# A change to a kernel

A Trainium2 kernel in raw Bass. Each change is traced through the code before it is run; then its result is given, and at the end why.

## The inputs

From the reference program:

~~~python
kernel_name = 'mk_xattn_seq_d4_seqx_r4_a7ee6d'
~~~

The reference program's inputs, by name, type and shape:

~~~text
x: float32 [16, 100, 256]
ctx_1024: float32 [16, 361, 256]
mask_BxS2_bf1: bool [16, 361]
L0_xattn_wq: float32 [256, 256]
L0_xattn_bq: float32 [256]
L0_xattn_wk: float32 [256, 256]
L0_xattn_bk: float32 [256]
L0_xattn_wv: float32 [256, 256]
L0_xattn_bv: float32 [256]
L0_xattn_wo: float32 [256, 256]
L0_xattn_bo: float32 [256]
L0_xattn_ln1_g: float32 [256]
L0_xattn_ln1_b: float32 [256]
L0_xattn_ln2_g: float32 [256]
L0_xattn_ln2_b: float32 [256]
L0_xattn_w1: float32 [256, 1024]
L0_xattn_b1: float32 [1024]
L0_xattn_w2: float32 [1024, 256]
L0_xattn_b2: float32 [256]
L1_xattn_wq: float32 [256, 1024]
L1_xattn_wk: float32 [256, 1024]
L1_xattn_wv: float32 [256, 1024]
L1_xattn_wo: float32 [1024, 256]
L1_xattn_norm_w: float32 [256]
L2_xattn_Wq: float32 [256, 1024]
L2_xattn_Wk: float32 [256, 1024]
L2_xattn_Wv: float32 [256, 1024]
L2_xattn_Wo: float32 [1024, 256]
L2_xattn_ln_gamma: float32 [256]
L2_xattn_ln_beta: float32 [256]
L3_xattn_Wq: float32 [256, 256]
L3_xattn_bq: float32 [256]
L3_xattn_Wk: float32 [256, 256]
L3_xattn_bk: float32 [256]
L3_xattn_Wv: float32 [256, 256]
L3_xattn_bv: float32 [256]
L3_xattn_Wo: float32 [256, 256]
L3_xattn_bo: float32 [256]
L3_xattn_gq: float32 [256]
L3_xattn_betaq: float32 [256]
L3_xattn_gkv: float32 [256]
L3_xattn_betakv: float32 [256]
~~~

## The kernel

This version passes the check below. Parts that the changes do not touch are left out, as marked.

~~~python
import concourse.bass as bass
from concourse import mybir
from contextlib import ExitStack
fp32 = mybir.dt.float32
f32r = mybir.dt.float32r
u8 = mybir.dt.uint8
ALU = mybir.AluOpType
ACT = mybir.ActivationFunctionType
AX = mybir.AxisListType
B, SQ, SK, E, H = 16, 100, 361, 256, 16
KE = E // 128
KV_TILES = -(-SK // 128)
KV_ROWS = [min(128, SK - 128 * t) for t in range(KV_TILES)]
SKP = 128 * KV_TILES
SKE = SK + SK % 2
PAIRS = B // 2
FF = 4 * E
NEG = 1.0e9
C_ID, C_COS, C_SIN, C_NEG = 0, 128, 128 + SKE, 128 + 2 * SKE
C_FILL, C_OWN = C_NEG + 1, C_NEG + 1 + SQ
C_END = C_OWN + 4
VEC_COLS, VEC_END = {}, 0
# ... lines 23 to 34 stand in the diff
        def sb(name, shape, dt=fp32):
            return stack.enter_context(nc.sbuf_tensor(name, shape, dt))
        def ps(name, shape):
            return stack.enter_context(nc.psum_tensor(name, shape, fp32))
        def sem(name):
            return stack.enter_context(nc.semaphore(name))
        X = sb("X", [SQ, B, E])
        CON = sb("CON", [128, C_END])
# ... lines 43 to 49 stand in the diff
        MX = sb("MX", [SQ, 2, H])
        DEN = sb("DEN", [SQ, 2, H])
        RDEN = sb("RDEN", [SQ, H])
        BN = sb("BN", [128, 6, 6])
        MV = sb("MV", [128, 6, 2])
        VE = sb("VE", [128, 6])
        EV = sb("EV", [128, 6])
        SQV = sb("SQV", [128, 6])
        RS = sb("RS", [128, 6])
        HALF = sb("HALF", [128, 6])
        BIAS = sb("BIAS", [128, 8])
        GQ = sb("GQ", [128, KE])
        strips_dram = nc.dram_tensor("strips", (2, 4, 32, 4, SKE), fp32, kind="Internal").ap()
        kept_dram = nc.dram_tensor("kept", (B, 2, 128, KE, SK), fp32, kind="Internal").ap()
        PJ = [ps(f"PJ{n}", [128, 512]) for n in range(2)]
        PSB = ps("PS", [128, 4, 512])
        PPB = ps("PP", [128, 2, 512])
        PS_ = [PSB[:, n, :] for n in range(2)]
        PO = [PSB[:, 2 + n, :] for n in range(2)]
        PP = [PPB[:, n, :] for n in range(2)]
        def col(name, k=0):
            c = VEC_COLS[name] + k
            return VEC[:, c:c + 1]
        PHASES = ["L0", "ffn", "wide", "L3"]
        names = ["L0", "ffn", "L1", "L2", "L3"]
        w_in = {n: [sem(f"{n}_w{c}_in") for c in range(3)] for n in names}
        wo_in = {n: sem(f"{n}_wo_in") for n in names}
        def raw(c, n):
            return W_RAW[:, c, 0:KE * n].rearrange("p (k n) -> p k n", k=KE)
        def load_weights(eng, n):
            if n == "ffn":
                eng.dma_start(raw(0, FF), a["L0_xattn_w1"].rearrange("(k p) n -> p k n", p=128)).then_inc(w_in[n][0], 16)
# ... lines 82 to 84 left out
            for c, which in enumerate("kvq"):
                eng.dma_start(raw(c, width), a[up + which].rearrange("(k p) n -> p k n", p=128)).then_inc(w_in[n][c], 16)
        def load_output_weights(eng, n):
            if n == "ffn":
                src = a["L0_xattn_w2"]
            elif n in ("L1", "L2"):
                src = a["L1_xattn_wo" if n == "L1" else "L2_xattn_Wo"]
            else:
                eng.dma_start(WO[:, 0:KE * E].rearrange("p (k n) -> p k n", k=KE),
                              a[n + ("_xattn_wo" if n == "L0" else "_xattn_Wo")].rearrange("(k p) n -> p k n", p=128)).then_inc(wo_in[n], 16)
                return
            eng.dma_start(WO[:, :].rearrange("p (t n) -> p t n", t=8),
                          src.rearrange("(t p) n -> p t n", p=128)).then_inc(wo_in[n], 16)
        def load_context(eng, n, slot, s_in):
            eng.dma_start(C[:, slot, 0:2, :], a["ctx_1024"][n, 0:256, :].rearrange("(t p) f -> p t f", p=128)).then_inc(s_in[slot], 16)
            eng.dma_start(C[0:KV_ROWS[2], slot, 2, :], a["ctx_1024"][n, 256:SK, :]).then_inc(s_in[slot], 16)
        s_c = [sem(f"context{n}_in") for n in range(2)]
# ... lines 102 to 108 stand in the diff
                load_weights(eng, "L0")
            @block.scalar
            def _(eng):
                eng.dma_start(CON[:, :], consts).then_inc(s_con, 16)
                eng.dma_start(VEC[:, :], a["vectors"]).then_inc(s_vec, 16)
            @block.vector
# ... lines 115 to 123 stand in the diff
              "k_high", "k_low", "q_high", "q_low", "x_high", "x_low", "c_high", "c_low", "v_taken", "po_taken", "inverse", "scaled",
              "o_taken", "added", "x_stats", "x_moments", "x_power", "x_rstd", "x_normed", "out_biased",
              "c_stats", "c_moments", "c_power", "c_rstd", "c_normed",
              "gain", "doubled_even", "doubled_odd", "w_high", "w_low", "biased", "bias_scaled", "bias_spread", "bo_made", "ones", "padded")}
        strips_out = [sem(f"narrow_strips{n}_out") for n in range(2)]
        strips_in = [[sem(f"narrow_strips{n}{t}_in") for t in range(2)] for n in range(2)]
        kept_out = [sem(f"narrow_kept{n}_out") for n in range(2)]
        kept_in = [sem(f"narrow_kept{n}_in") for n in range(2)]
# ... lines 132 to 135 left out
        def narrow_layer(nm):
            first = nm == "L0"
            NSLOT = 4
# ... lines 139 to 142 left out
            def local(name, shape, dt=fp32):
                return here.enter_context(nc.sbuf_tensor(f"{nm}_{name}", shape, dt))
            WH, WL = local("WH", [128, 2048], f32r), local("WL", [128, 2048], f32r)
            RAWD = local("RAWD", [128, KE, 512])
# ... lines 147 to 152 left out
            XN = local("XN", [SQ, 2, E])
            XTH, XTL = local("XTH", [128, KE, 2 * SQ], f32r), local("XTL", [128, KE, 2 * SQ], f32r)
            P = local("P", [SQ, 8, SKP])
# ... lines 156 to 158 left out
            OT = local("OT", [128, 2 * KE, SQ])
            BO = local("BO", [SQ, E])
# ... lines 161 to 210 left out
            def taken(key):
# ... lines 212 to 217 left out
            def bank(key):
                return PJ[job_no[key] % 2]
            with nc.Block() as block:
# ... lines 221 to 293 left out
                def _(pe):
                    def begin(key):
                        n = job_no[key]
                        if n >= 2:
                            pe.wait_ge(*taken(order[n - 2]))
                        return PJ[n % 2]
                    def product3(dst, pairs):
                        todo = [x for lh, ll, rh, rl in pairs for x in ((lh, rh), (lh, rl), (ll, rh))]
# ... lines 302 to 337 left out
                    def values(key):
# ... lines 339 to 342 left out
                        for t in ((0, 1) if n == 0 else (2,)):
                            r = KV_ROWS[t]
                            todo = [x for k in range(KE) for lh, ll in [[c[:, s % 2, k, 128 * t:128 * t + r] for c in (CTH2, CTL2)]]
# ... lines 346 to 424 left out
                    def turn(g, i):
                        pe.wait_ge(Z["exped"], 4 * g + 2 * i + 2)
                        if i:
                            pe.wait_ge(Z["unloaded_even"], g + 1)
                        elif g:
                            pe.wait_ge(Z["unloaded_odd"], g)
                        for n in range(2):
                            for t in range(KV_TILES):
                                last = nc.tensor.transpose(PPB[:, n, SQ * t:SQ * t + SQ], P[:, (4 * g + 2 * i + n) % 8, 128 * t:128 * t + 128],
                                                           ident[0:SQ, 0:SQ])
                        last.then_inc(Z["turned"], 1)
# ... lines 436 to 454 left out
                def _(act):
                    def split_high(c):
                        gain = nm + "cg"
# ... lines 458 to 465 left out
                        for k in range(KE):
                            src = RAWD[:, k, :] if c == 2 else raw(c, E)[:, k, :]
# ... lines 468 to 514 left out
                    def exponential(g, j):
# ... lines 516 to 519 left out
                        nc.scalar.activation(P[:, (4 * g + j) % 8, 0:SK], PSB[0:SQ, j, 0:SK], ACT.Exp, bias=MX[:, s % 2, 4 * q + j:4 * q + j + 1],
                                             scale=1.0).then_inc(Z["exped"], 1)
# ... lines 522 to 535 left out
                    for s, q in SLOTS:
                        a_, b_ = jobs_at(s, q)
                        g = NSLOT * s + q
                        turns = 1 <= g <= NSLOT * B
# ... lines 540 to 552 left out
                def _(dve):
                    def split_low(c):
                        dve.wait_ge(Z["w_high"], c + 1)
                        at, n = ((WK, E), (WV, E), (WQ, 512))[c]
                        for k in range(KE):
                            src = RAWD[:, k, :] if c == 2 else raw(c, E)[:, k, :]
# ... lines 559 to 566 left out
                    def biases(key):
                        dve.wait_ge(Z["made"], job_no[key] + 1)
                        at = VEC_COLS[nm + "bk"]
                        nc.vector.tensor_tensor(BIAS[:, :], bank(key)[:, 0:8], VEC[:, at:at + 8], ALU.add).then_inc(Z["biased"], 1)
                        dve.wait_ge(Z["biased"], 1)
                        nc.vector.tensor_copy(OT[:, KE:2 * KE, :], BIAS[:, 2:4].unsqueeze(2).to_broadcast([128, KE, SQ])).then_inc(Z["bias_spread"], 1)
                        nc.vector.tensor_scalar(BIAS[:, 4:8], BIAS[:, 4:8], 0.25, None, ALU.mult).then_inc(Z["bias_scaled"], 1)
                        dve.wait_ge(Z["bias_scaled"], 1)
                    def plain_low(key, lo, hi, src, high, n, low):
                        dve.wait_ge(Z[high], n)
                        nc.vector.tensor_tensor(lo, src, hi.bitcast(fp32), ALU.subtract).then_inc(Z[low], 1)
                    def biased_low(key, lo, hi, src, bias, high, n, low):
                        dve.wait_ge(Z[high], n)
                        nc.vector.scalar_tensor_tensor(out=lo, in0=src, scalar=bias, in1=hi.bitcast(fp32), op0=ALU.add, op1=ALU.subtract).then_inc(Z[low], 1)
                    def normal(key):
                        s = key[1]
                        src = bank(key)[0:SQ, 0:512].rearrange("p (h r) -> p h r", h=H)
                        dve.wait_ge(Z["made"], job_no[key] + 1)
                        nc.vector.reciprocal(RDEN[:, :], src[:, :, 16]).then_inc(Z["inverse"], 1)
# ... lines 586 to 588 left out
                        nc.vector.tensor_tensor(ON[:, :].rearrange("p (h d) -> p h d", h=H), src[:, :, 0:16], RDEN[:, :].unsqueeze(2).to_broadcast([SQ, H, 16]),
                                                ALU.mult).then_inc(Z["scaled"], 1)
                    def finish(key):
# ... lines 592 to 595 left out
                        nc.vector.tensor_tensor(x, bank(key)[0:SQ, 0:E], x, ALU.add).then_inc(Z["added"], 1)
                    def job(key):
# ... lines 598 to 602 left out
                        elif kind == "Q":
                            biased_low(key, QB[:, s // 2 % 2, n, :], QA[:, s // 2 % 2, n, :], bank(key)[:, 0:2 * SQ], BIAS[:, 4 + n:5 + n], "q_high",
                                       2 * s + n + 1, "q_low")
                        elif kind == "C":
                            if s >= 2:
                                dve.wait_ge(kept_out[s % 2], 32 * (s // 2))
                            plain_low(key, CTL2[:, s % 2, n, 0:SK], CTH2[:, s % 2, n, 0:SK], bank(key)[:, 0:SK], "c_high", KE * s + n + 1, "c_low")
                        elif kind == "X":
                            plain_low(key, XTL[:, :, :].rearrange("p k n -> p (k n)"), XTH[:, :, :].rearrange("p k n -> p (k n)"), bank(key)[:, 0:4 * SQ],
                                      "x_high", s // 2 + 1, "x_low")
                        elif kind == "N":
                            normal(key)
                        elif kind == "O":
                            finish(key)
                        elif kind == "B":
# ... lines 618 to 624 stand in the diff
                        s, q = divmod(g, NSLOT)
                        dve.wait_ge(Z["scored"], g + 1)
                        nc.vector.tensor_reduce(MX[:, s % 2, 4 * q + 2 * i:4 * q + 2 * i + 2], PSB[0:SQ, 2 * i:2 * i + 2, 0:SK], AX.X, ALU.max,
                                                negate=True).then_inc(Z["maxed"], 1)
                    def unload(g):
                        dve.wait_ge(Z["turned"], 2 * g + 2)
                        if g >= QUADS:
                            dve.wait_ge(Z["made"], job_no["P", (g - QUADS) // NSLOT, 0] + 1)
                        nc.vector.tensor_copy(pt(g)[:, 2 * KV_TILES * SQ:4 * KV_TILES * SQ].rearrange("p (n c) -> p n c", n=2),
                                              PPB[:, :, 0:KV_TILES * SQ]).then_inc(Z["unloaded_odd"], 1)
                    def context_stats(s, t):
                        if t == 0:
                            dve.wait_ge(s_c[s % 2], 32 * (s // 2 + 1))
                        last = nc.vector.bn_stats(BN[0:KV_ROWS[t], t, :], C[0:KV_ROWS[t], s % 2, t, :])
# ... lines 639 to 658 left out
                    def x_norm(u):
                        dve.wait_ge(Z["x_rstd"], u // 2 + 1)
                        if u:
                            dve.wait_ge(Z["made"], job_no["X", u - 2, 0] + 1)
# ... lines 663 to 671 left out
                    nc.vector.tensor_scalar(GQ[:, :], VEC[:, at:at + KE], 0.25, None, ALU.mult).then_inc(Z["gain"], 1)
# ... lines 673 to 697 left out
                    for s, q in SLOTS:
                        a_, b_ = jobs_at(s, q)
                        g = NSLOT * s + q
                        turns = 1 <= g <= NSLOT * B
# ... lines 702 to 723 left out
                def _(pool):
                    def context_norm(s):
                        pool.wait_ge(Z["c_moments"], s + 1)
                        nc.gpsimd.tensor_scalar(EV[:, 0:KV_TILES], MV[:, 0:KV_TILES, 1], 1e-5, None, ALU.add).then_inc(Z["c_power"], 1)
                        pool.wait_ge(Z["c_power"], s + 1)
                        nc.gpsimd.tensor_tensor(RS[:, 0:KV_TILES], EV[:, 0:KV_TILES], HALF[:, 0:KV_TILES], ALU.pow).then_inc(Z["c_rstd"], 1)
# ... lines 730 to 735 left out
                    def x_rstd(u):
                        pool.wait_ge(Z["x_moments"], u // 2 + 1)
                        nc.gpsimd.tensor_scalar(EV[:, 4:6], MV[:, 4:6, 1], 1e-5, None, ALU.add).then_inc(Z["x_power"], 1)
                        pool.wait_ge(Z["x_power"], u // 2 + 1)
                        nc.gpsimd.tensor_tensor(RS[:, 4:6], EV[:, 4:6], HALF[:, 4:6], ALU.pow).then_inc(Z["x_rstd"], 1)
                    def out_bias(s):
                        pool.wait_ge(Z["x_normed"], s // 2 + 1)
                        if s == 0:
                            pool.wait_ge(Z["bo_made"], 1)
                        nc.gpsimd.tensor_tensor(X[:, s, :], X[:, s, :], BO[:, :], ALU.add).then_inc(Z["out_biased"], 1)
                    nc.gpsimd.memset(P[:, :, SK:SKP], 0.0)
                    for half in (CTH2, CTL2):
                        last = nc.gpsimd.memset(half[:, :, :, SK:SKE].bitcast(fp32), 0.0)
                    last.then_inc(Z["padded"], 1)
                    if first:
                        context_norm(0)
                    x_rstd(0)
                    if first:
                        context_norm(1)
                    x_rstd(2)
                    for s in range(B):
                        if first and s + 2 < B:
                            context_norm(s + 2)
                        if s % 2 and s + 3 < B:
                            x_rstd(s + 3)
                        out_bias(s)
# ... lines 762 to 898 stand in the diff
            NB, NT = 4, 3
            BANKS = [*PJ, PSB[:, 3, :]]
            PO = PSB[:, 2, :]
            WK, WV, WQ = 0, 2048, 4096
            Z = {k: sem("wide_" + k) for k in
                 ("made", "scored", "maxed", "exped", "turned", "unloaded_even", "unloaded_odd", "weighed",
                  "k_high", "k_low", "q_high", "q_low", "x_high", "x_low", "c_high", "c_low", "v_taken",
                  "inverse", "repeated", "spread", "scaled", "added",
# ... lines 907 to 909 left out
            ctx_in = [sem(f"wide_context{n}_in") for n in range(2)]
            mask_in = [sem(f"wide_mask{n}_in") for n in range(2)]
            wo2_in = sem("wide_wo2_in")
            COLS = {"K": WK, "V": WV, "Q": WQ}
            here = ExitStack()
            def local(name, shape, dt=fp32):
                return here.enter_context(nc.sbuf_tensor(f"wide_{name}", shape, dt))
            WH, WL = local("WH", [128, 6144], f32r), local("WL", [128, 6144], f32r)
# ... lines 918 to 921 left out
            T32 = local("T32", [128, NT, SKE])
            SH, AC = local("SH", [128, NB, SKE]), local("AC", [128, NB, SKE])
            COSM, SINM, MF = local("COSM", [128, SKE]), local("SINM", [128, SKE]), local("MF", [128, SKE])
# ... lines 925 to 927 left out
            XN = local("XN", [SQ, 2, E])
            XTH, XTL = local("XTH", [128, KE, 2 * SQ], f32r), local("XTL", [128, KE, 2 * SQ], f32r)
            P = local("P", [SQ, 4, SKP])
            PT = local("PT", [128, 4, KV_TILES * SQ])
            RX = local("RX", [SQ, H // 2 * 64])
            OT = local("OT", [128, 8, SQ])
            Y = local("Y", [SQ, E])
# ... lines 935 to 960 left out
            CHUNKS = [(0, "K", 0, 512), (0, "K", 512, 1024), (0, "Q", 0, 1024), (0, "V", 0, 512), (0, "V", 512, 1024),
# ... lines 962 to 971 left out
            def chunk_of(W, c):
                _, m, n0, n1 = CHUNKS[c]
                return W[:, COLS[m]:COLS[m] + 2048].rearrange("p (k n) -> p k n", k=KE)[:, :, n0:n1]
            def raw_chunk(c):
                _, m, n0, n1 = CHUNKS[c]
# ... lines 977 to 981 left out
            def bank(key):
                return BANKS[job_no[key] % 3]
            def taken(key):
# ... lines 985 to 994 left out
            with nc.Block() as block:
# ... lines 996 to 1023 left out
                def _(pe):
                    def begin(key):
                        n = job_no[key]
                        if n >= 3:
                            pe.wait_ge(*taken(order[n - 3]))
                        return BANKS[n % 3]
                    def product3(dst, pairs):
                        todo = [x for lh, ll, rh, rl in pairs for x in ((lh, rh), (lh, rl), (ll, rh))]
# ... lines 1032 to 1049 left out
                    def query_turn(key):
# ... lines 1051 to 1056 left out
                        for k in range(KE):
                            for v in range(2):
                                src = X[:, s - B + v, :] if rope(s) else XN[:, v, :]
# ... lines 1060 to 1104 left out
                    def turn(g):
                        for i in range(2):
                            pe.wait_ge(Z["exped"], 2 * g + i + 1)
                            if g:
                                pe.wait_ge(Z[("unloaded_even", "unloaded_odd")[i]], g)
                            for t in range(KV_TILES):
                                last = nc.tensor.transpose(PP[i][:, SQ * t:SQ * t + SQ], P[:, (2 * g + i) % 4, 128 * t:128 * t + 128], ident[0:SQ, 0:SQ])
                            last.then_inc(Z["turned"], 1)
# ... lines 1113 to 1147 left out
                def _(act):
# ... lines 1149 to 1210 left out
                    def exponential(g, i):
# ... lines 1212 to 1216 left out
                        nc.scalar.activation(P[:, (2 * g + i) % 4, 0:SK], PS_[i][0:SQ, 0:SK], ACT.Exp, bias=MX[:, s % 2, h:h + 1],
                                             scale=1.0, accum_out=DEN[:, s % 2, h:h + 1]).then_inc(Z["exped"], 1)
# ... lines 1219 to 1223 left out
                    turns = list(turn_no)
# ... lines 1225 to 1258 left out
                def _(dve):
                    def split_low(c):
                        l, m, _, _ = CHUNKS[c]
                        dve.wait_ge(Z["w_high"], c + 1)
                        hi, lo, src = chunk_of(WH, c), chunk_of(WL, c), raw_chunk(c)
                        if l == 0 and m == "Q":
                            for k in range(KE):
                                last = nc.vector.scalar_tensor_tensor(out=lo[:, k], in0=src[:, k], scalar=col("nw", k), in1=hi[:, k].bitcast(fp32),
                                                                      op0=ALU.mult, op1=ALU.subtract)
# ... lines 1268 to 1317 left out
                    def maximum(g):
                        s, p = divmod(g, HP)
                        dve.wait_ge(Z["scored"], g + 1)
                        nc.vector.tensor_reduce(MX[:, s % 2, 2 * p:2 * p + 2], PSB[0:SQ, 0:2, 0:SK], AX.X, ALU.max, negate=True).then_inc(Z["maxed"], 1)
                    def unload(g):
# ... lines 1323 to 1325 left out
                        nc.vector.tensor_copy(PT[:, (2 * g) % 4, :], PP[0][:, 0:KV_TILES * SQ]).then_inc(Z["unloaded_even"], 1)
# ... lines 1327 to 1335 left out
                    def scale(s, r):
                        dve.wait_ge(Z["spread"], 2 * s + r + 1)
                        dve.wait_ge(Z["weighed"], HP * s + 4 * r + 4)
                        o = OT[:, 4 * r:4 * r + 4, :].rearrange("p t q -> p (t q)")
                        nc.vector.tensor_tensor(o, PO[:, 0:4 * SQ], o, ALU.mult).then_inc(Z["scaled"], 1)
                    def finish(key):
                        s = key[1]
                        x = X[:, s % B, :]
                        dve.wait_ge(Z["made"], job_no[key] + 1)
                        nc.vector.tensor_tensor(x, bank(key)[0:SQ, 0:E], x, ALU.add).then_inc(Z["added"], 1)
                    def post_stats(s):
                        dve.wait_ge(Z["added"], s + 1)
                        nc.vector.bn_stats(BN[0:SQ, 3, :], X[:, s - B, :]).then_inc(Z["p_stats"], 1)
# ... lines 1349 to 1360 stand in the diff
                        if v == 1:
                            last.then_inc(Z["x_stats"], 1)
                    def x_moments(s):
                        dve.wait_ge(Z["x_stats"], s // 2 + 1)
                        for v in range(2):
                            last = nc.vector.bn_aggr(MV[0:SQ, 4 + v, :], BN[0:SQ, 4 + v, :])
                        last.then_inc(Z["x_moments"], 1)
                    def x_norm(s):
                        dve.wait_ge(Z["x_rstd"], s // 2 + 1)
                        if s:
                            dve.wait_ge(Z["made"], job_no["X", s - 2, 0] + 1)
                        for v in range(2):
                            last = nc.vector.tensor_scalar(XN[:, v, :], X[:, s + v, :], RS[0:SQ, 4 + v:5 + v], None, ALU.mult)
                        last.then_inc(Z["x_normed"], 1)
                    turns = list(turn_no)
# ... lines 1376 to 1440 left out
                def _(pool):
# ... lines 1442 to 1469 left out
                    def rotate(key):
                        r = turn_no[key]
                        slot, n = r % NB, SKE if key[0] == "K" else 2 * SQ
                        src, ac, sh, c, t = T32[:, r % NT, 0:n], AC[:, slot, 0:n], SH[:, slot, 0:n], COSM[:, :], SINM[:, :]
                        if key[0] == "Q":
                            src, ac, sh = [x.rearrange("p (v q) -> p v q", v=2) for x in (src, ac, sh)]
# ... lines 1476 to 1483 left out
                    turns = list(turn_no)
# ... lines 1485 to 1520 left out
def vectors(a):
    import numpy as np
    out = np.zeros((128, VEC_END), np.float32)
    def tiles(name, src):
        v = np.asarray(a[src]).reshape(-1, 128)
        for k in range(v.shape[0]):
            out[:, VEC_COLS[name] + k] = v[k]
    for p, names in (("L0", ("ln1_g", "ln1_b", "ln1_g", "ln1_b")), ("L3", ("gkv", "betakv", "gq", "betaq"))):
        for v, src in zip(("cg", "cb", "xg", "xb"), names):
            tiles(p + v, f"{p}_xattn_{src}")
        tiles(p + "bk", f"{p}_xattn_bk")
        tiles(p + "bv", f"{p}_xattn_bv")
# ... lines 1533 to 1539 stand in the diff
    import numpy as np
    import concourse.bacc as bacc
    from concourse.bass_utils import run_bass_kernel_spmd
    nc = bacc.Bacc("TRN2", target_bir_lowering=False, num_devices=1, dynamic_dma_scratch_size=2048)
    arrays, args = {}, {}
    for name, value in inputs.items():
        v = np.ascontiguousarray(value)
# ... lines 1547 to 1561 left out
~~~

## The check

Each version is built for the chip and then run in the instruction-level simulator with its race detector on. The run must end, and the outputs must be finite and agree with the reference within bounds. A version can fail by a data race, a semaphore race, a deadlock, NaN or inf, wrong values, a read of memory that it has not written, or a refusal by the build. The simulator fills memory that was never written with NaN and refuses most reads of bytes that still belong to an earlier tile.

## Change 1, to the kernel above

~~~diff
--- before.py
+++ after.py
@@ -23,12 +23,8 @@
 for _p in ("L0", "L3"):
     for _v, _n in (("cg", KE), ("cb", KE), ("xg", KE), ("xb", KE), ("bk", KE), ("bv", KE), ("bq", 4)):
         VEC_COLS[_p + _v], VEC_END = VEC_END, VEC_END + _n
-for _v, _n in (("g2", KE), ("b2n", KE), ("b1", FF // 128), ("nw", KE)):
+for _v, _n in (("g2", KE), ("b2n", KE), ("b1", FF // 128), ("b2", KE), ("nw", KE)):
     VEC_COLS[_v], VEC_END = VEC_END, VEC_END + _n
-PASSED = []
-def wait_apart(eng, s, value):
-    eng.wait_ge(s, value)
-    eng.sem_inc(PASSED[0], 1)
 def build(nc, a, consts, out):
     stack = ExitStack()
     with stack:
@@ -43,7 +39,7 @@
         ident = CON[:, C_ID:C_ID + 128]
         cos, sin = CON[:, C_COS:C_COS + SKE], CON[:, C_SIN:C_SIN + SKE]
         VEC = sb("VEC", [128, VEC_END])
-        ROWS = sb("ROWS", [SQ, 5, E])
+        ROWS = sb("ROWS", [SQ, 4, E])
         W_RAW = sb("W_RAW", [128, 3, 2048])
         WO = sb("WO", [128, 2048])
         C = sb("C", [128, 2, KV_TILES, E])
@@ -102,7 +98,7 @@
         s_con, s_vec, s_rows = sem("con_in"), sem("vectors_in"), sem("rows_in")
         s_x = [sem(f"x{n}_in") for n in range(2)]
         with nc.Block() as block:
-            row_src = ["L0_xattn_bo", "L0_xattn_b2", "L2_xattn_ln_gamma", "L2_xattn_ln_beta", "L3_xattn_bo"]
+            row_src = ["L0_xattn_bo", "L2_xattn_ln_gamma", "L2_xattn_ln_beta", "L3_xattn_bo"]
             @block.sync
             def _(eng):
                 load_context(eng, 0, 0, s_c)
@@ -115,9 +111,6 @@
             def _(eng):
                 eng.memset(HALF[:, :], -0.5)
                 eng.memset(MV[:, :, :], 1.0)
-        PASSED[:] = [sem("passed")]
-        S = {k: sem("ffn_" + k) for k in
-             ("high_w", "low_w", "product", "taken", "rounded", "split", "summed", "added", "stats", "moments", "powers", "rstd", "normed")}
         s_out = sem("out_written")
         NZ = {k: sem("narrow_" + k) for k in
              ("made", "scored", "maxed", "exped", "turned", "unloaded_even", "unloaded_odd",
@@ -618,7 +611,7 @@
                             dve.wait_ge(Z["made"], job_no[key] + 1)
                             if first:
                                 dve.wait_ge(s_rows, 16 * len(row_src))
-                            nc.vector.tensor_tensor(BO[:, :], bank(key)[0:SQ, 0:E], ROWS[:, 0 if first else 4, :], ALU.add).then_inc(Z["bo_made"], 1)
+                            nc.vector.tensor_tensor(BO[:, :], bank(key)[0:SQ, 0:E], ROWS[:, 0 if first else 3, :], ALU.add).then_inc(Z["bo_made"], 1)
                         elif kind == "W":
                             biases(key)
                     def maximum(g, i):
@@ -762,137 +755,209 @@
             here.close()
         def feed_forward():
             G = 4
-            groups = B // G
-            nf = FF // 128
+            GS = G * SQ
+            groups, nf = B // G, FF // 128
+            U = groups * nf
+            Z = {k: sem("ffn_" + k) for k in
+                 ("w1_high", "w1_low", "w2_high", "w2_low", "hid_made", "out_made", "turn_made", "back_made",
+                  "hid_taken", "hid_high", "hid_low", "gained", "y_high", "y_low", "out_taken", "added",
+                  "stats", "moments", "powers", "rstd", "normed")}
             here = ExitStack()
             def local(name, shape, dt=fp32):
                 return here.enter_context(nc.sbuf_tensor(f"ffn_{name}", shape, dt))
-            WH, WL = local("WH", [128, KE * FF], f32r), local("WL", [128, KE * FF], f32r)
+            W1H, W1L = local("W1H", [128, KE, FF], f32r), local("W1L", [128, KE, FF], f32r)
+            W2H, W2L = local("W2H", [128, nf, E], f32r), local("W2L", [128, nf, E], f32r)
             YN = local("YN", [SQ, G, E])
-            YH, YL = local("YH", [128, KE, G * SQ], f32r), local("YL", [128, KE, G * SQ], f32r)
-            HT = local("HT", [128, nf, G * SQ])
-            T32 = local("T32", [128, KE, G * SQ])
-            P = local("P", [SQ, G, E])
-            banks = [*PJ, *PS_, *PP, PO[0]]
-            nb = len(banks)
-            HID, TURN, OUT = KE, KE + nf, KE + nf + KE
-            per = nf + KE + G
-            assert per % nb == 0
-            def loop(eng, body):
-                with eng.Fori(0, groups - 1) as i:
-                    body(i, False)
-                body(groups - 1, True)
+            T32 = local("T32", [128, KE, GS])
+            YH, YL = local("YH", [128, 2, KE, GS], f32r), local("YL", [128, 2, KE, GS], f32r)
+            H32 = local("H32", [128, 3, GS])
+            HH, HL = local("HH", [128, 4, GS], f32r), local("HL", [128, 4, GS], f32r)
+            OT = local("OT", [128, KE, GS])
+            hid = PJ
+            outs = [[PSB[:, 2 * n + k, :] for k in range(KE)] for n in range(2)]
+            turns = PP
+            w1, w2 = raw(0, FF), WO[:, :].rearrange("p (t n) -> p t n", t=nf)
+            HALVES = [slice(FF // 2 * n, FF // 2 * n + FF // 2) for n in range(2)]
+            def stream():
+                for u in range(U + 2):
+                    yield u, u // nf, u % nf
             with nc.Block() as block:
                 @block.sync
                 def _(sp):
                     load_output_weights(sp, "ffn")
                     clear_narrow(sp)
-                    sp.wait_ge(S["low_w"], 1)
+                    sp.wait_ge(Z["w1_low"], 2)
                     load_weights(sp, "L1")
                 @block.tensor
                 def _(pe):
-                    pe.sem_inc(S["taken"], nb)
-                    def begin(i, n):
-                        pe.wait_ge(S["taken"], i * per + (n + 1))
-                        return banks[n % nb]
-                    def turn(i, n0, group):
-                        pe.wait_ge(S["normed"], group + 1)
+                    def hidden(u):
+                        i, t = divmod(u, nf)
+                        pe.wait_ge(Z["w1_low"], 1 + 2 * t // nf)
+                        pe.wait_ge(Z["y_low"], KE * (i + 1))
+                        if u >= 2:
+                            pe.wait_ge(Z["hid_taken"], u - 1)
+                        c = slice(128 * t, 128 * t + 128)
+                        todo = [x for k in range(KE) for x in ((W1H[:, k, c], YH[:, i % 2, k, :]), (W1H[:, k, c], YL[:, i % 2, k, :]),
+                                                               (W1L[:, k, c], YH[:, i % 2, k, :]))]
+                        for m, (x, y) in enumerate(todo):
+                            last = nc.tensor.matmul(hid[u % 2][:, 0:GS], x, y, start=m == 0, stop=m == len(todo) - 1)
+                        last.then_inc(Z["hid_made"], 1)
+                    def output(u):
+                        i, t = divmod(u, nf)
+                        pe.wait_ge(Z["w2_low"], 1)
+                        pe.wait_ge(Z["hid_low"], u + 1)
+                        if t == 0 and i >= 2:
+                            pe.wait_ge(Z["out_taken"], KE * (i - 1))
                         for k in range(KE):
-                            bank = begin(i, n0 + k)
-                            for g in range(G):
-                                last = nc.tensor.transpose(bank[:, SQ * g:SQ * g + SQ], YN[:, g, 128 * k:128 * k + 128], ident[0:SQ, 0:SQ])
-                            last.then_inc(S["product"], 1)
-                    turn(0, 0, 0)
-                    pe.wait_ge(S["low_w"], 1)
-                    def body(i, last_group):
-                        pe.wait_ge(S["split"], i * KE + KE)
-                        for t in range(nf):
-                            bank = begin(i, HID + t)
-                            todo = [x for k in range(KE) for lh, ll in [[W[:, FF * k + 128 * t:FF * k + 128 * t + 128] for W in (WH, WL)]]
-                                    for x in ((lh, YH[:, k, :]), (lh, YL[:, k, :]), (ll, YH[:, k, :]))]
-                            for m, (x, y) in enumerate(todo):
-                                last = nc.tensor.matmul(bank[:, 0:G * SQ], x, y, start=m == 0, stop=m == len(todo) - 1)
-                            last.then_inc(S["product"], 1)
-                        if not last_group:
-                            turn(i, TURN, i + 1)
-                        pe.wait_ge(wo_in["ffn"], 16)
-                        pe.wait_ge(S["taken"], i * per + (HID + nf + nb))
+                            c = slice(128 * k, 128 * k + 128)
+                            for m, (x, y) in enumerate(((W2H, HH), (W2H, HL), (W2L, HH))):
+                                last = nc.tensor.matmul(outs[i % 2][k][:, 0:GS], x[:, t, c], y[:, u % 4, :], start=t == 0 and m == 0,
+                                                        stop=t == nf - 1 and m == 2)
+                        last.then_inc(Z["out_made"], 1)
+                    def turn(i, k):
+                        pe.wait_ge(Z["normed"], i + 1)
+                        if i >= 3:
+                            pe.wait_ge(Z["added"], G * (i - 3) + 2 * k + 2)
+                        elif i:
+                            pe.wait_ge(Z["gained"], KE * (i - 1) + k + 1)
                         for g in range(G):
-                            bank = begin(i, (TURN if last_group else OUT) + g)
-                            for t in range(nf):
-                                last = nc.tensor.matmul(bank[0:SQ, 0:E], HT[:, t, SQ * g:SQ * g + SQ], WO[:, E * t:E * t + E],
-                                                        start=t == 0, stop=t == nf - 1)
-                            last.then_inc(S["product"], 1)
-                    loop(pe, body)
+                            last = nc.tensor.transpose(turns[k][:, SQ * g:SQ * g + SQ], YN[:, g, 128 * k:128 * k + 128], ident[0:SQ, 0:SQ])
+                        last.then_inc(Z["turn_made"], 1)
+                    def back(i, half):
+                        pe.wait_ge(Z["out_taken"], KE * (i + 1))
+                        if i + 2 < groups:
+                            pe.wait_ge(Z["gained"], KE * (i + 2) + half + 1)
+                        else:
+                            pe.wait_ge(Z["added"], G * (i - 1) + 2 * half + 2)
+                        for v in range(2):
+                            g = 2 * half + v
+                            for k in range(KE):
+                                last = nc.tensor.transpose(turns[half][0:SQ, E * v + 128 * k:E * v + 128 * k + 128],
+                                                           OT[:, k, SQ * g:SQ * g + SQ], ident)
+                        last.then_inc(Z["back_made"], 1)
+                    for k in range(KE):
+                        turn(0, k)
+                    for u, i, t in stream():
+                        if u < U:
+                            hidden(u)
+                        if u >= 2:
+                            output(u - 2)
+                        if i + 1 < groups and t in (3, 4):
+                            turn(i + 1, t - 3)
+                        if 0 < i < groups and t in (5, 6):
+                            back(i - 1, t - 5)
+                    for half in range(2):
+                        back(groups - 1, half)
                 @block.scalar
                 def _(act):
-                    act.wait_ge(w_in["ffn"][0], 16)
-                    nc.scalar.activation(WH[:, :], W_RAW[:, 0, :], ACT.Copy).then_inc(S["high_w"], 1)
-                    def gain(i, n0):
+                    def split_w1(n):
+                        act.wait_ge(w_in["ffn"][0], 16)
+                        nc.scalar.activation(W1H[:, :, HALVES[n]], w1[:, :, HALVES[n]], ACT.Copy).then_inc(Z["w1_high"], 1)
+                    def gain(i, k):
+                        act.wait_ge(Z["turn_made"], KE * i + k + 1)
+                        if i:
+                            act.wait_ge(Z["y_low"], KE * (i - 1) + k + 1)
+                        nc.scalar.activation(T32[:, k, :], turns[k][:, 0:GS], ACT.Identity, bias=col("b2n", k), scale=col("g2", k)).then_inc(Z["gained"], 1)
+                    def hidden(u):
+                        act.wait_ge(Z["hid_made"], u + 1)
+                        if u >= 3:
+                            act.wait_ge(Z["hid_low"], u - 2)
+                        nc.scalar.activation(H32[:, u % 3, :], hid[u % 2][:, 0:GS], ACT.Gelu, bias=col("b1", u % nf)).then_inc(Z["hid_taken"], 1)
+                        act.wait_ge(Z["hid_taken"], u + 1)
+                        if u >= 4:
+                            act.wait_ge(Z["out_made"], u - 3)
+                        nc.scalar.activation(HH[:, u % 4, :], H32[:, u % 3, :], ACT.Copy).then_inc(Z["hid_high"], 1)
+                    def output(i):
+                        act.wait_ge(Z["out_made"], nf * (i + 1))
+                        if i:
+                            act.wait_ge(Z["back_made"], 2 * i)
                         for k in range(KE):
-                            act.wait_ge(S["product"], i * per + (n0 + k + 1))
-                            nc.scalar.activation(T32[:, k, :], banks[(n0 + k) % nb][:, 0:G * SQ], ACT.Identity, bias=col("b2n", k),
-                                                 scale=col("g2", k)).then_inc(S["taken"], 1)
-                    gain(0, 0)
-                    def body(i, last_group):
-                        for t in range(nf):
-                            act.wait_ge(S["product"], i * per + (HID + t + 1))
-                            nc.scalar.activation(HT[:, t, :], banks[(HID + t) % nb][:, 0:G * SQ], ACT.Gelu, bias=col("b1", t)).then_inc(S["taken"], 1)
-                        if not last_group:
-                            gain(i, TURN)
-                        act.wait_ge(S["summed"], i * G + 1)
-                        for g in range(G):
-                            n = (TURN if last_group else OUT) + g
-                            act.wait_ge(S["product"], i * per + (n + 1))
-                            nc.scalar.activation(P[:, g, 0:E], banks[n % nb][0:SQ, 0:E], ACT.Copy).then_inc(S["taken"], 1)
-                    loop(act, body)
+                            nc.scalar.activation(OT[:, k, :], outs[i % 2][k][:, 0:GS], ACT.Identity, bias=col("b2", k), scale=1.0).then_inc(Z["out_taken"], 1)
+                    split_w1(0)
+                    split_w1(1)
+                    for k in range(KE):
+                        gain(0, k)
+                    act.wait_ge(wo_in["ffn"], 16)
+                    nc.scalar.activation(W2H[:, :, :], w2, ACT.Copy).then_inc(Z["w2_high"], 1)
+                    for u, i, t in stream():
+                        if u < U:
+                            hidden(u)
+                        if i and t == 2 and i < groups:
+                            output(i - 1)
+                        if i + 1 < groups and t in (3, 4):
+                            gain(i + 1, t - 3)
+                    output(groups - 1)
                 @block.vector
                 def _(dve):
-                    dve.sem_inc(S["summed"], 1)
-                    dve.wait_ge(S["high_w"], 1)
-                    nc.vector.tensor_tensor(WL[:, :], W_RAW[:, 0, :], WH[:, :].bitcast(fp32), ALU.subtract).then_inc(S["low_w"], 1)
-                    def normalise(group):
-                        rows = [X[:, group * G + g, :] for g in range(G)]
+                    def split_w1(n):
+                        dve.wait_ge(Z["w1_high"], n + 1)
+                        nc.vector.tensor_tensor(W1L[:, :, HALVES[n]], w1[:, :, HALVES[n]], W1H[:, :, HALVES[n]].bitcast(fp32),
+                                                ALU.subtract).then_inc(Z["w1_low"], 1)
+                    def stats(i):
                         for g in range(G):
-                            last = nc.vector.bn_stats(BN[0:SQ, g, :], rows[g])
-                        last.then_inc(S["stats"], 1)
-                        wait_apart(dve, S["stats"], group + 1)
+                            last = nc.vector.bn_stats(BN[0:SQ, g, :], X[:, G * i + g, :])
+                        last.then_inc(Z["stats"], 1)
+                    def moments(i):
+                        dve.wait_ge(Z["stats"], i + 1)
                         for g in range(G):
                             last = nc.vector.bn_aggr(MV[0:SQ, g, :], BN[0:SQ, g, :])
-                        last.then_inc(S["moments"], 1)
-                        dve.wait_ge(S["rstd"], group + 1)
+                        last.then_inc(Z["moments"], 1)
+                    def normalise(i):
+                        dve.wait_ge(Z["rstd"], i + 1)
+                        if i:
+                            dve.wait_ge(Z["turn_made"], KE * i)
                         for g in range(G):
-                            last = nc.vector.tensor_scalar(YN[:, g, :], rows[g], MV[0:SQ, g, 0:1], RS[0:SQ, g:g + 1], ALU.subtract, ALU.mult)
-                        last.then_inc(S["normed"], 1)
-                    def split(i, n0, group):
-                        for k in range(KE):
-                            dve.wait_ge(S["taken"], i * per + (n0 + k + 1 + nb))
-                            nc.vector.tensor_copy(YH[:, k, :], T32[:, k, :]).then_inc(S["rounded"], 1)
-                            dve.wait_ge(S["rounded"], group * KE + (k + 1))
-                            nc.vector.tensor_tensor(YL[:, k, :], T32[:, k, :], YH[:, k, :].bitcast(fp32), ALU.subtract).then_inc(S["split"], 1)
+                            last = nc.vector.tensor_scalar(YN[:, g, :], X[:, G * i + g, :], MV[0:SQ, g, 0:1], RS[0:SQ, g:g + 1], ALU.subtract, ALU.mult)
+                        last.then_inc(Z["normed"], 1)
+                    def split(i, k):
+                        dve.wait_ge(Z["gained"], KE * i + k + 1)
+                        if i >= 2:
+                            dve.wait_ge(Z["hid_made"], nf * (i - 1))
+                        nc.vector.tensor_copy(YH[:, i % 2, k, :], T32[:, k, :]).then_inc(Z["y_high"], 1)
+                        dve.wait_ge(Z["y_high"], KE * i + k + 1)
+                        nc.vector.tensor_tensor(YL[:, i % 2, k, :], T32[:, k, :], YH[:, i % 2, k, :].bitcast(fp32), ALU.subtract).then_inc(Z["y_low"], 1)
+                    def hidden(u):
+                        dve.wait_ge(Z["hid_high"], u + 1)
+                        if u >= 4:
+                            dve.wait_ge(Z["out_made"], u - 3)
+                        nc.vector.tensor_tensor(HL[:, u % 4, :], H32[:, u % 3, :], HH[:, u % 4, :].bitcast(fp32), ALU.subtract).then_inc(Z["hid_low"], 1)
+                    def add(i, half):
+                        dve.wait_ge(Z["back_made"], 2 * i + half + 1)
+                        for v in range(2):
+                            x = X[:, G * i + 2 * half + v, :]
+                            nc.vector.tensor_tensor(x, turns[half][0:SQ, E * v:E * v + E], x, ALU.add).then_inc(Z["added"], 1)
+                    stats(0)
+                    moments(0)
+                    split_w1(0)
                     normalise(0)
-                    split(0, 0, 0)
-                    def body(i, last_group):
-                        if not last_group:
-                            normalise(i + 1)
-                            split(i, TURN, i + 1)
-                        for g in range(G):
-                            x = X[:, i * G + g, :]
-                            dve.wait_ge(S["taken"], i * per + ((TURN if last_group else OUT) + g + 1 + nb))
-                            nc.vector.tensor_tensor(x, x, P[:, g, 0:E], ALU.add).then_inc(S["added"], 1)
-                            dve.wait_ge(S["added"], i * G + (g + 1))
-                            nc.vector.tensor_tensor(x, x, ROWS[:, 1, :], ALU.add).then_inc(S["summed"], 1)
-                    loop(dve, body)
+                    split_w1(1)
+                    for k in range(KE):
+                        split(0, k)
+                    dve.wait_ge(Z["w2_high"], 1)
+                    nc.vector.tensor_tensor(W2L[:, :, :], w2, W2H[:, :, :].bitcast(fp32), ALU.subtract).then_inc(Z["w2_low"], 1)
+                    for u, i, t in stream():
+                        if u < U:
+                            hidden(u)
+                        if i + 1 < groups:
+                            if t == 0:
+                                stats(i + 1)
+                            elif t == 1:
+                                moments(i + 1)
+                            elif t == 2:
+                                normalise(i + 1)
+                            elif t in (4, 5):
+                                split(i + 1, t - 4)
+                        if 0 < i < groups and t in (5, 6):
+                            add(i - 1, t - 5)
+                    for half in range(2):
+                        add(groups - 1, half)
                 @block.gpsimd
                 def _(pool):
-                    def rstd(group):
-                        wait_apart(pool, S["moments"], group + 1)
-                        nc.gpsimd.tensor_scalar(EV[:, 0:G], MV[:, 0:G, 1], 1e-5, None, ALU.add).then_inc(S["powers"], 1)
-                        pool.wait_ge(S["powers"], group + 1)
-                        nc.gpsimd.tensor_tensor(RS[:, 0:G], EV[:, 0:G], HALF[:, 0:G], ALU.pow).then_inc(S["rstd"], 1)
-                    rstd(0)
-                    with pool.Fori(0, groups - 1) as i:
-                        rstd(i + 1)
+                    for i in range(groups):
+                        pool.wait_ge(Z["moments"], i + 1)
+                        nc.gpsimd.tensor_scalar(EV[:, 0:G], MV[:, 0:G, 1], 1e-5, None, ALU.add).then_inc(Z["powers"], 1)
+                        pool.wait_ge(Z["powers"], i + 1)
+                        nc.gpsimd.tensor_tensor(RS[:, 0:G], EV[:, 0:G], HALF[:, 0:G], ALU.pow).then_inc(Z["rstd"], 1)
             here.close()
         def wide_layers():
             NS, HP = 2 * B, H // 2
@@ -1349,12 +1414,12 @@
                         dve.wait_ge(Z["p_stats"], s - B + 1)
                         nc.vector.bn_aggr(MV[0:SQ, 3, :], BN[0:SQ, 3, :]).then_inc(Z["p_moments"], 1)
                         dve.wait_ge(Z["p_moments"], s - B + 1)
-                        nc.vector.scalar_tensor_tensor(out=Y[:, :], in0=X[:, s - B, :], scalar=MV[0:SQ, 3, 0:1], in1=ROWS[:, 2, :],
+                        nc.vector.scalar_tensor_tensor(out=Y[:, :], in0=X[:, s - B, :], scalar=MV[0:SQ, 3, 0:1], in1=ROWS[:, 1, :],
                                                        op0=ALU.subtract, op1=ALU.mult).then_inc(Z["centred"], 1)
                     def post(s):
                         dve.wait_ge(Z["p_rstd"], s - B + 1)
                         dve.wait_ge(Z["centred"], s - B + 1)
-                        nc.vector.scalar_tensor_tensor(out=X[:, s - B, :], in0=Y[:, :], scalar=RS[0:SQ, 3:4], in1=ROWS[:, 3, :],
+                        nc.vector.scalar_tensor_tensor(out=X[:, s - B, :], in0=Y[:, :], scalar=RS[0:SQ, 3:4], in1=ROWS[:, 2, :],
                                                        op0=ALU.mult, op1=ALU.add).then_inc(Z["posted"], 1)
                     def x_stats(s, v):
                         last = nc.vector.bn_stats(BN[0:SQ, 4 + v, :], X[:, s + v, :])
@@ -1533,7 +1598,7 @@
         h = np.asarray(a[f"{p}_xattn_bq"]).reshape(4, 4, 1, 16)
         at = VEC_COLS[p + "bq"]
         out[:, at:at + 4] = np.broadcast_to(h, (4, 4, 2, 16)).reshape(4, 128).T
-    for v, src in (("g2", "L0_xattn_ln2_g"), ("b2n", "L0_xattn_ln2_b"), ("b1", "L0_xattn_b1"), ("nw", "L1_xattn_norm_w")):
+    for v, src in (("g2", "L0_xattn_ln2_g"), ("b2n", "L0_xattn_ln2_b"), ("b1", "L0_xattn_b1"), ("b2", "L0_xattn_b2"), ("nw", "L1_xattn_norm_w")):
         tiles(v, src)
     return out
 def kernel(**inputs):
~~~

### Trace

1. The hunks in order.
- VEC gains columns "b2" (KE = 2); PASSED and `wait_apart` go.
- ROWS shrinks from 5 rows to 4.
- `row_src` loses `L0_xattn_b2`.
- The old dictionary S and the `passed` semaphore go.
- The narrow `BO` read uses row 0 or 3.
- `feed_forward` is rewritten: new Z (21 semaphores), W1H/W1L, W2H/W2L, YN, T32, YH/YL (2 slots), H32 (3), HH/HL (4), OT. Banks: PJ as `hid`, PSB 0..3 as `outs`, PP as `turns`.
- The wide `post_stats` and `post` read ROWS 1 and 2.
- `vectors` fills "b2".

2. Constants: GS = 400, groups = 4, nf = 8, U = 32. `stream()` runs u = 0..33; the last two trips have i = 4, t = 0, 1.

3. Are the row indices still right? The new order is L0 bo 0, gamma 1, beta 2, L3 bo 3. The reads use 0/3, 1 and 2, which match. `s_rows` is waited at `16 * len(row_src)`, which shrinks with the list. "b2" has 256 values, hence 2 columns, and `tiles` fills both. The row load loop itself is left out.

4. Space. The ffn locals per partition are 16384 + 16384 + 4096 + 3200 + 12800 + 4800 + 12800 + 3200 = 73664 bytes. In the wide block WH and WL take 49152, and its other printed locals bring it past 90000 with the same globals. Space is not a limit. Each output of 400 fp32 is 1600 bytes, inside one 2 KiB bank.

5. Weights. ACT splits W1 by halves after `w_in["ffn"][0]`; DVE follows on `w1_high` n+1. PE waits `1 + 2 * t // nf`, which is 1 for t = 0..3 and 2 for t = 4..7, and column 128t reaches 512 exactly at t = 4. SP overwrites W_RAW only after `w1_low` 2, which follows both readers of both halves. WO has two readers, ACT after `wo_in["ffn"]` and DVE after `w2_high`; PE waits `w2_low`.

6. Startup: can it lock? DVE does stats, moments, split_w1(0), then normalise(0) on `rstd` 1 from Pool. ACT reaches gain(0,0) after both halves and waits `turn_made` 1. PE's turn(0,0) needs `normed` 1, which DVE gives before split_w1(1). Then `gained` 1, 2 lead to `y_low` 2, and PE hidden(0) starts. ACT makes W2H after gain(0,1), DVE makes W2L, and output(0) at PE step 2 gets `w2_low`. No cycle.

7. `hid` banks. hidden(u) waits `hid_taken` u-1, the Gelu of u-2 on the same PJ bank. At u = 2 the value is 1, at u = 31 it is 30. Matches.

8. H32, HH and HL. Gelu(u) writes slot u % 3 after `hid_low` u-2, the subtraction of u-3, which itself followed `hid_high` of u-3; so both readers are finished. The Copy waits `hid_taken` u+1, its own producer, as needed since ScalarE order alone does not make a read safe. HH and HL slot u % 4 wait `out_made` u-3, i.e. output(u-4). PE issues output(u-4) at its step u-2, before hidden(u), so ACT and DVE never wait on a later PE step.

9. YH/YL and T32. gain(i,k) waits `y_low` 2(i-1)+k+1, exactly split(i-1,k). split(i,k) for i = 2 waits `hid_made` 8, all of group 0; for i = 3, 16. hidden at u = 8 needs `y_low` 4; DVE does split(1,0), split(1,1) at steps 4 and 5, from gains at ACT steps 3 and 4. Closed.

10. The `turns` banks carry two uses, so could turn and back overwrite each other? The PE order on bank 0 is turn(0), turn(1) at u = 3, turn(2) at u = 11, back(0) at 13, turn(3) at 19, back(1) at 21, back(2) at 29, back(3) at the end.
- turn(1,0) waits `gained` 1, turn(2,0) waits 3.
- back(0,0) waits `gained` 5 = gain(2,0).
- turn(3,0) waits `added` 2 = both adds of add(0,0).
- back(1,0) waits `gained` 7 = gain(3,0).
- back(2,0) waits `added` 6 = add(1,0); back(3,0) waits 10 = add(2,0).

Bank 1 is the same with +1 in gained and +2 in added. Every writer follows the last reader of the bank, so no PE write meets an ACT or DVE read there; the Trainium skill's PSUM page makes such a meeting in one bank and quadrant a collision error.

11. `outs`. Group i uses PSB 0,1 or 2,3, one bank per k, so `start` at t = 0, m = 0 clears only its own bank. The skill's PSUM page says a clear covers a whole bank; k = 0 and k = 1 lie in different banks, and hid and turns in others, so the interleaving is harmless. Group 2 waits `out_taken` 2, group 3 waits 4: output(0) and output(1), both k.

12. OT. output(i) on ACT waits `back_made` 2i before overwriting; back waits `out_taken` 2(i+1). ACT output(0) is at step 10 and needs `out_made` 8 from PE step 9. output(1) at step 18 needs `back_made` 2 from PE steps 13, 14.

13. Middle trip, u = 13: DVE does hidden(13), split(2,1) on `gained` 6 (ACT step 12), then add(0,0) on `back_made` 1. PE at 13 does hidden (`hid_taken` 12), output(11) (`hid_low` 12, DVE step 11), then back(0,0). All sources are earlier steps. turn(2,0) needs `normed` 3 from DVE step 10. No cycle.

14. Tail: PE steps 32, 33 issue output(30), output(31); ACT then does output(3) on `out_made` 32, `back_made` 6 (back(2,1) at PE step 30). Then back(3), add(3). Everything ends.

15. Statistics. YN is rewritten after `turn_made` 2i. Could moments(i+1) overwrite MV while normalise(i) reads it? split(i) on DVE waits `gained`, which follows `turn_made`, which follows `normed`; hence ordered. The BN rewrite follows normalise(i)'s wait on `rstd`, which follows moments(i). Pool's EV and RS rewrites wait `moments`, later than normalise. The Pool chain EV to RS waits `powers`.

16. Operands. add has one PSUM input and X from SBUF, at most one as required. back transposes [128,100] with the full ident into [100,128]; turn transposes [100,128] with ident[0:100, 0:100]. The region gain reads, 128 by 400, is fully written by four transposes; add reads 256v..256v+255, written by k = 0, 1. Nothing unwritten is read. GpSimd touches only SBUF.

17. Values: out = W2^T h + b2 transposed back and added to X equals the old X + h W2 + b2. The W2 product goes from fp32 to three f32r terms, dropping only low times low. Error is tiny.

18. The removed names S, PASSED and `wait_apart` appear in no printed remaining line; `clear_narrow`'s body is left out. Semaphores grow by 7, and the printed names total below the 256 on the core, of which some are reserved.

19. The riskiest new access is back on the `turns` banks shared with turn. It is closed by `pe.wait_ge(Z["gained"], KE * (i + 2) + half + 1)` and the two `added` waits. No fault was found; the forecast is that it passes.

Verdict before the run: it passes the check (chance of passing: 88 in 100).

### Result

The version passed the check. It also gave the right result on a Trainium2 chip.

## Why change 1 passed

A near version deadlocked:

~~~text
DeadlockException: Deadlock detected!
simulate(): machine quiescent with 15 timeline(s) still parked — deadlock:
  Core 0: ACT waits for PE, PE waits for DVE, DVE waits for ACT.
  Core 0: ACT is stuck at I-7982 (EventSemaphore, just before kernel.py:859): ffn_turn_made (Sem187) is 4 and must be >= 5. PE I-7466 (Matmult, kernel.py:824) would add 1, but comes 3 instructions after I-7463, where PE is stuck; 3 more instructions would add to it.
  Core 0: PE is stuck at I-7463 (Matmult, kernel.py:824): ffn_added (Sem196) is 0 and must be >= 2. DVE I-8242 (TensorTensor, kernel.py:927) would add 1, but comes 10 instructions after I-8226, where DVE is stuck; 15 more instructions would add to it.
[cut]
~~~

From that version to this one:

~~~diff
--- before.py
+++ after.py
@@ -817,6 +817,6 @@
                     def turn(i, k):
                         pe.wait_ge(Z["normed"], i + 1)
-                        if i >= 2:
-                            pe.wait_ge(Z["added"], G * (i - 2) + 2 * k + 2)
+                        if i >= 3:
+                            pe.wait_ge(Z["added"], G * (i - 3) + 2 * k + 2)
                         elif i:
                             pe.wait_ge(Z["gained"], KE * (i - 1) + k + 1)
@@ -826,6 +826,7 @@
                     def back(i, half):
                         pe.wait_ge(Z["out_taken"], KE * (i + 1))
-                        pe.wait_ge(Z["gained"], KE * min(i + 2, groups - 1) + half + 1 if i + 2 < groups else KE * groups)
-                        if i + 2 >= groups and i:
+                        if i + 2 < groups:
+                            pe.wait_ge(Z["gained"], KE * (i + 2) + half + 1)
+                        else:
                             pe.wait_ge(Z["added"], G * (i - 1) + 2 * half + 2)
                         for v in range(2):
~~~

It holds because PE's waits on the shared `turns` banks follow the order in which PE issues the work. On bank 0 that order is turn(1) at u = 3, turn(2) at u = 11, back(0) at 13, turn(3) at 19 and back(1) at 21.

The last reader before turn(2,0) is therefore gain(1,0), and the passing code waits `gained` 3 for it. turn(3,0) waits `Z["added"], G * (i - 3) + 2 * k + 2`, which is 2. back(0,0) issued at 13 leads to those two adds, so they can arrive.

The near version used `i >= 2` with `G * (i - 2)`. Its turn(2,0) then waited `added` 2. Those increments come from add(0,0), which needs back(0,0), and PE issues that only at u = 13, behind the stuck turn. The hunk in `back` does not touch this: it only drops a wait on `gained` 8 for groups 2 and 3.

The message fits. PE waits for `ffn_added` 2 and has 0. ACT waits for `ffn_turn_made` 5, which is gain(2,0)'s `KE * i + k + 1`, and has 4. DVE's wait is not named; it is likely hidden(12), waiting for `hid_high` 13.

The rule comes from the code and the message: a wait must not need an increment that follows it on its own queue. The chip run covers the passing version; no chip run of the near version is shown.

The trace in hindsight. The forecast was right. Step 10 decided it: its PE order and its values 1, 3, 5, 2, 7, 6 and 10 recount correctly, and the 3 of turn(2,0) and the 2 of turn(3,0) are the values that separate the two versions. Step 13 adds that turn(2,0) has its sources.

One false step. Step 13: "All sources are earlier steps" fails for the DVE work it lists: hidden(13) waits `hid_high` 14 from ACT's step 13, and add(0,0) waits `back_made` 1 from PE's step 13. For PE it holds.

Steps 3 and 18 rest partly on left-out lines, the row load and `clear_narrow`. Step 18's semaphore total counts printed names alone, while the message already numbers one Sem196; the successful build settles that doubt, and the pass those two.

To carry over. When one PSUM bank serves two uses issued in turn by one engine, write out that engine's issue order and check that each wait names the last reader before it, not one whose producer is issued later on the same queue.
